# A change to a kernel

A Trainium2 kernel in Tile for eight cores. Each change is traced through the code before it is run; then its result is given, and at the end why.

## The inputs

From the reference program:

~~~python
kernel_name = 'mk_seq_postln_d1_jaxref_r8_859f54'
~~~

The reference program's inputs, by name, type and shape, before any split over the cores:

~~~text
L0_attn_x: bfloat16 [1, 2048, 128]
L0_attn_Wqkv: bfloat16 [1536, 128]
L0_attn_Wo: bfloat16 [128, 512]
L0_ffn_ln_g: bfloat16 [128]
L0_ffn_ln_b: bfloat16 [128]
L0_ffn_aw1: bfloat16 [128, 512]
L0_ffn_ab1: bfloat16 [512]
L0_ffn_aw2: bfloat16 [512, 128]
L0_ffn_ab2: bfloat16 [128]
L0_ffn_gate_w: bfloat16 [128, 6]
L0_ffn_gate_b: bfloat16 [6]
L0_ffn_ew1: bfloat16 [6, 128, 256]
L0_ffn_eb1: bfloat16 [6, 256]
L0_ffn_ew2: bfloat16 [6, 256, 128]
L0_ffn_eb2: bfloat16 [6, 128]
L0_ffn_gens: bfloat16 [4, 128, 128]
L0_ffn_gc_w: bfloat16 [256, 1]
L0_ffn_gc_b: bfloat16 [1]
~~~

## The kernel

This version passes the check below.

~~~python
import numpy as np
import ml_dtypes
from concourse import mybir
import concourse.bass as bass
from concourse.masks import make_identity
BF = mybir.dt.bfloat16
F32 = mybir.dt.float32
F32R = mybir.dt.float32r
I32 = mybir.dt.int32
U32 = mybir.dt.uint32
AF = mybir.ActivationFunctionType
OP = mybir.AluOpType
AX = mybir.AxisListType
ET = mybir.EngineType
T = 2048
D = 128
HD = 64
NEG = -1.0e30
EPS = 1e-5
SAFE = 70.0
LIM = 16.0 * SAFE
EPS2 = EPS * EPS / (1.0 + EPS)
KX = float(np.sqrt(128.0 / (1.0 + EPS)))
K1 = float(np.sqrt(128.0))
B_H = 0
B_AB = 2048
B_EX = 2200
B_EPS = 2976
B_G = 2980
B_W = 3008
CW = 648
def input_shard_spec():
    return {
        "L0_attn_Wqkv": (("core_a", "core_b", "hbm"), None),
        "L0_ffn_gens": (("core_a", "core_b"), None, None),
    }
def _tables():
    bf = ml_dtypes.bfloat16
    pos = np.arange(T, dtype=np.float32)[:, None]
    div = np.exp(np.arange(0, HD, 2, dtype=np.float32) * np.float32(-np.log(10000.0) / HD)).astype(np.float32)
    ang = (pos * div).astype(np.float32)
    pe = np.stack([np.sin(ang), np.cos(ang)], axis=-1).reshape(T, HD)
    pet = np.concatenate([pe.T, pe.T], axis=0)
    c = np.zeros((128, CW), np.float32)
    c[:, 0:128] = np.eye(128)
    s = np.arange(128)[:, None]
    t = np.arange(128)[None, :]
    c[:, 128:256] = np.where(t < s, 0.0, 1.0)
    c[:, 256:384] = np.eye(128) - 1.0 / 128.0
    c[:, 384:512] = np.where(t < s, NEG, 0.0)
    c[:64, 512:576] = 1.0
    c[64:, 576:640] = 1.0
    c[:, 640:648] = np.arange(8)[None, :]
    return np.concatenate([c, pet], axis=1).astype(bf)
def kernel(tc, ins, outs):
    nc = tc.nc
    P = 128
    x = ins["L0_attn_x"]
    out = outs[0]
    tab_d = nc.inline_tensor(_tables(), name="tab")
    pid = nc.sync.partition_id()
    groups = [list(range(8))]
    V = nc.vector
    stt = nc.vector.scalar_tensor_tensor
    mm = nc.tensor.matmul
    with (
        tc.sbuf_pool(name="sb", bufs=1) as sb,
        tc.sbuf_pool(name="wk", bufs=2) as wk,
        tc.sbuf_pool(name="pp", bufs=12) as ppool,
        tc.psum_pool(name="psS", bufs=2) as psS,
        tc.psum_pool(name="psO", bufs=2) as psO,
        tc.psum_pool(name="psM", bufs=2) as psM,
    ):
        with tc.manual_schedule(engines={ET.PE, ET.DVE, ET.Activation, ET.SP, ET.Pool}):
            wT = sb.tile([P, 320], BF, name="wT")
            xT = sb.tile([P, T], BF, name="xT")
            cst = sb.tile([P, CW + T], BF, name="cst")
            pet = cst[:, CW : CW + T]
            wq = sb.tile([96, 2, P], BF, name="wq")
            nc.sync.dma_start_transpose(out=xT[:, 0:512], in_=x[0, 0:512, :])
            nc.scalar.dma_start(out=wq[:], in_=ins["L0_attn_Wqkv"][:, :].rearrange("(n p) e -> p n e", p=96))
            nc.scalar.dma_start(out=pet[:, 0:512], in_=tab_d[:, CW : CW + 512])
            nc.sync.dma_start_transpose(out=xT[:, 512:1024], in_=x[0, 512:1024, :])
            nc.scalar.dma_start(out=pet[:, 512:1024], in_=tab_d[:, CW + 512 : CW + 1024])
            nc.sync.dma_start_transpose(out=xT[:, 1024:2048], in_=x[0, 1024:2048, :])
            nc.sync.dma_start(out=cst[:, 0:CW], in_=tab_d[:, 0:CW])
            nc.sync.dma_start(out=pet[:, 1024:2048], in_=tab_d[:, CW + 1024 : CW + 2048])
            nc.scalar.preload_act_table_set("exp_and_others")
            idt = sb.tile([P, P], BF, name="idt")
            make_identity(nc, idt[:])
            ident = idt[:]
            bz = sb.tile([P, B_W], BF, name="bz")
            nc.gpsimd.memset(bz[:], 0.0)
            nc.gpsimd.memset(bz[0:1, B_EPS : B_EPS + 1], float(np.sqrt(128.0 * EPS2)))
            nc.gpsimd.memset(bz[0:1, B_G : B_G + 8], NEG)
            spare = sb.tile([P, 12, 65], F32, name="spare")
            nc.gpsimd.memset(spare[:], 0.0)
            tri = cst[:, 128:256]
            cent = cst[:, 256:384]
            maskT = cst[:, 384:512]
            wz = sb.tile([P, 512], BF, name="wz")
            V.memset(wz[:], 0.0)
            selqk = sb.tile([P, P], BF, name="selqk")
            V.memset(selqk[:], 0.0)
            V.memset(selqk[0:64, 0:64], 1.0)
            V.memset(selqk[64:128, 64:128], 1.0)
            st_ = {}
            NSQ = 3
            def r32(name):
                return sb.tile([P, 256], F32R, name=name)
            gen = sb.tile([P, 256], BF, name="gen")
            nc.sync.dma_start(out=gen[:, 0:128], in_=ins["L0_ffn_gens"][0, :, :])
            nc.sync.dma_start_transpose(out=gen[:, 128:256], in_=ins["L0_ffn_gens"][0, :, :])
            B1 = r32("B1")
            nc.gpsimd.tensor_scalar(B1[:], gen[:], 1.0 / (1 << NSQ), None, OP.mult)
            idp = sb.tile([P, 256], F32, name="idp")
            nc.gpsimd.tensor_copy(idp[:, 0:128], ident)
            nc.gpsimd.tensor_copy(idp[:, 128:256], ident)
            BI = sb.tile([P, 256], F32, name="BI")
            nc.gpsimd.tensor_tensor(BI[:], B1[:], idp[:], OP.add)
            P1 = sb.tile([P, 256], F32, name="P1")
            nc.gpsimd.tensor_scalar(P1[:], B1[:], 0.25, None, OP.mult)
            nc.gpsimd.tensor_tensor(P1[:], P1[:], idp[:], OP.add)
            st_.update(B1=B1, BI=BI, P1=P1)
            a2T = sb.tile([P, 512], BF, name="a2T")
            nc.sync.dma_start_transpose(out=a2T[:], in_=ins["L0_ffn_aw2"][:, :])
            e2T = sb.tile([P, 1536], BF, name="e2T")
            e2v = ins["L0_ffn_ew2"][:, :, :].rearrange("e h d -> (e h) d")
            nc.sync.dma_start_transpose(out=e2T[:, 0:1024], in_=e2v[0:1024, :])
            nc.sync.dma_start_transpose(out=e2T[:, 1024:1536], in_=e2v[1024:1536, :])
            lsum = sb.tile([P, P], F32, name="lsum")
            V.memset(lsum[:], 0.0)
            V.memset(lsum[0:1, :], 1.0)
            V.memset(lsum[64:65, :], 1.0)
            ones = sb.tile([P, P], BF, name="ones")
            V.memset(ones[:], 1.0)
            va = sb.tile([P, 16, HD + 1], BF, name="va")
            V.memset(va[:, :, HD : HD + 1], 1.0)
            nhalf = sb.tile([P, 2], F32, name="nhalf")
            V.memset(nhalf[:], -0.5)
            u2 = [sb.tile([P, 129], F32, name=f"u2{h}") for h in range(2)]
            for h in range(2):
                nc.gpsimd.memset(u2[h][:, 128:129], float(np.sqrt(128.0 * EPS)))
            one1 = sb.tile([P, 1], F32, name="one1")
            V.memset(one1[:], 1.0)
            keep = sb.tile([P, 1], F32, name="keep")
            V.memset(keep[:], 1.0)
            pz = psM.tile([P, 512], F32, name="m")
            for _ in range(6):
                mm(pz[:], lhsT=wz[:, 0:128], rhs=wz[:], start=True, stop=True)
            pw = psS.tile([P, 2, 512], F32, name="s")[:, 0, :]
            for n in range(2):
                mm(pw[:, 96 * n : 96 * n + 96], lhsT=wq[:, n, :], rhs=ident[0:96, 0:96], start=True, stop=True)
            for _ in range(2):
                mm(pz[:], lhsT=wz[:, 0:128], rhs=wz[:], start=True, stop=True)
            V.tensor_copy(wT[:, 0:192], pw[:, 0:192])
            V.tensor_copy(wT[:, 192:256], wT[:, 64:128])
            V.tensor_copy(wT[:, 256:320], wT[:, 0:64])
            A = sb.tile([P, T], BF, name="A")
            B = sb.tile([P, T], BF, name="B")
            sq = sb.tile([P, T], BF, name="sq")
            nmx = sb.tile([P, 4], F32, name="nmx")
            run = sb.tile([P, 4], F32, name="run")
            sc = sb.tile([P, 3], F32, name="sc")
            flag = sb.tile([1, 1], I32, name="flag")
            pb_ = {}
            pa_ = {}
            def proj(c):
                cs = slice(512 * c, 512 * c + 512)
                a_ = psM.tile([P, 512], F32, name="m")[:]
                pa_[c] = a_
                mm(a_, lhsT=wT[:, 0:128], rhs=xT[:, cs], start=True, stop=False)
                mm(a_, lhsT=ident, rhs=pet[:, cs], start=False, stop=True)
            def projb(c):
                cs = slice(512 * c, 512 * c + 512)
                pb_[c] = psO.tile([P, 512], F32, name="o")
                mm(pb_[c][:], lhsT=wT[:, 192:320], rhs=xT[:, cs], start=True, stop=True)
            def aevac(c):
                cs = slice(512 * c, 512 * c + 512)
                if c < 2:
                    nc.scalar.activation(sq[:, cs], pa_[c], AF.Square)
                nc.scalar.activation(A[:, cs], pa_[c], AF.Identity)
            def badd(c):
                cs = slice(512 * c, 512 * c + 512)
                V.tensor_tensor(B[:, cs], pb_[c][:], pet[:, cs], OP.add)
            def swap(c):
                cs = slice(512 * c, 512 * c + 512)
                nc.sync.dma_start(out=B[0:64, cs], in_=A[64:128, cs])
                nc.sync.dma_start(out=B[64:128, cs], in_=A[0:64, cs])
            def square(c):
                cs = slice(512 * c, 512 * c + 512)
                V.tensor_tensor(sq[:, cs], A[:, cs], A[:, cs], OP.mult)
            pn_ = {}
            def bn(c):
                cs = slice(512 * c, 512 * c + 512)
                if c == 0:
                    pn = psS.tile([P, 2, 512], F32, name="s")[:, 0, :]
                else:
                    pn = psM.tile([P, 512], F32, name="m")[:]
                pn_[c] = pn
                mm(pn, lhsT=selqk[:], rhs=sq[:, cs], start=True, stop=True)
                V.tensor_reduce(nmx[:, c : c + 1], pn, AX.X, OP.max)
                if c > 0:
                    V.tensor_reduce(run[:, c : c + 1], nmx[:, 0 : c + 1], AX.X, OP.max)
            def bl(c):
                pn = pn_[c]
                src = nmx if c == 0 else run
                mm(pn[:, 0:1], lhsT=lsum[:], rhs=src[:, c : c + 1], start=True, stop=True)
                if c < 3:
                    V.tensor_scalar(sc[:, c : c + 1], pn[:, 0:1], LIM, 0.125, OP.is_le, OP.mult)
                else:
                    V.tensor_scalar(flag[:], pn[0:1, 0:1], LIM, None, OP.is_gt)
            pv_ = {}
            def v_mm(g):
                pv = psO.tile([P, 512], F32, name="o") if g == 0 else psM.tile([P, 512], F32, name="m")
                pv_[g] = pv
                for b in range(8):
                    bb = 8 * g + b
                    mm(pv[:, 64 * b : 64 * b + 64], lhsT=xT[:, 128 * bb : 128 * bb + 128], rhs=wT[:, 128:192], start=True, stop=True)
            def v_evac(g):
                src = pv_[g][:].rearrange("p (b d) -> p b d", d=64)
                dst = va[:, 8 * g : 8 * g + 8, 0:HD]
                V.tensor_copy(dst, src)
            an = [sb.tile([P, 8, HD], BF, name=f"an{h}") for h in range(2)]
            rcv = [sb.tile([P, 8, HD], BF, name=f"rcv{h}") for h in range(2)]
            def full(c):
                return [[(c, 2 * p, 0, 0), (c, 2 * p + 1, 0, 512)] for p in range(2 * c)]
            def diag(c):
                d = 4 * c
                return [(c, d, 0, 0), (c, d + 1, 1, 512), (c, d + 3, 3, 896)]
            po = {}
            stS = {}
            ptS = {}
            def qk(n_, piece):
                s_ = psS.tile([P, 2, 512], F32, name="s")
                sf = s_[:].rearrange("p a b -> p (a b)")
                for (c, sbk, off, pos) in piece:
                    n = 512 - 128 * off
                    h = pos // 512
                    k_ = (B if h == 0 else A)[64 * h : 64 * h + 64, 128 * sbk : 128 * sbk + 128]
                    q_ = (A if h == 0 else B)[64 * h : 64 * h + 64, 512 * c + 128 * off : 512 * c + 512]
                    mm(sf[:, pos : pos + n], lhsT=k_, rhs=q_, start=(pos % 512 == 0), stop=True, skip_group_check=True)
                for (c, sbk, off, pos) in piece:
                    if sbk >= 4 * c:
                        mm(sf[:, pos : pos + 128], lhsT=ident, rhs=maskT, start=False, stop=True, skip_group_check=True)
                stS[n_] = sf
            def ex(n_, piece, scale):
                tot = max(pos + 512 - 128 * off for (_, _, off, pos) in piece)
                pt = ppool.tile([P, 1024], BF, name="pt")
                nc.scalar.activation(pt[:, 0:tot], stS[n_][:, 0:tot], AF.Exp, scale=scale)
                ptS[n_] = pt
            def pv(n_, piece, chunk, last=False):
                first = chunk not in po
                if first:
                    po[chunk] = [psO.tile([P, 512], F32, name="o") for _ in range(2)]
                pt = ptS[n_]
                es = [e for e in piece if e[0] == chunk]
                for e in es:
                    (c, sbk, off, pos) = e
                    for tb in range(off, 4):
                        a = pos + 128 * (tb - off)
                        for h in range(2):
                            mm(
                                po[c][h][:, 65 * tb : 65 * tb + 65], lhsT=pt[64 * h : 64 * h + 64, a : a + 128],
                                rhs=va[64 * h : 64 * h + 64, sbk, :], start=first, stop=last and e is es[-1] and tb == 3, skip_group_check=True,
                            )
                        first = False
            def evac(c):
                p0, p1 = po[c]
                t1 = wk.tile([P, 260], F32, name="t1")
                if c < 1:
                    V.tensor_copy(t1[:], p1[:, 0:260])
                    V.tensor_tensor(t1[:], t1[:], p0[:, 0:260], OP.add)
                else:
                    stt(t1[:], p1[:, 0:260], keep[:], spare[:, 4 * c - 4 : 4 * c, :].rearrange("p a b -> p (a b)"), OP.mult, OP.add)
                    stt(t1[:], p0[:, 0:260], keep[:], t1[:], OP.mult, OP.add)
                yield
                tv = t1[:].rearrange("p (t d) -> p t d", d=65)
                rl = wk.tile([P, 4, 1], F32, name="rl")
                V.reciprocal(rl[:], tv[:, :, 64:65])
                V.tensor_tensor(an[c // 2][:, 4 * (c % 2) : 4 * (c % 2) + 4, :], tv[:, :, 0:64], rl[:].broadcast_to([P, 4, 64]), OP.mult)
            def exchange(h):
                with tc.collective(replica_groups=groups, shared_outs=[rcv[h][:]], sems=1) as cc:
                    (recv,) = cc.sems
                    cc.remote_dma_broadcast_einops(rcv[h][:], an[h][:], remote_sem=recv, rearrange="R p S f -> S p R f")
                    cc.wait_inc(recv, 16, acquire=[rcv[h][:]])
            lo, hi = slice(0, 128), slice(128, 256)
            def pair_mm(l0, r0, l1, r1):
                pe_ = psM.tile([P, 512], F32, name="m")
                mm(pe_[:, 0:128], lhsT=l0, rhs=r0, start=True, stop=True)
                mm(pe_[:, 128:256], lhsT=l1, rhs=r1, start=True, stop=True)
                return pe_[:, 0:256]
            def ex1():
                B1 = st_["B1"]
                B2 = r32("B2")
                V.tensor_copy(B2[:], pair_mm(B1[:, hi], B1[:, lo], B1[:, lo], B1[:, hi]))
                st_["B2"] = B2
            def ex2a():
                B1, B2, BI, P1 = st_["B1"], st_["B2"], st_["BI"], st_["P1"]
                B3 = r32("B3")
                V.tensor_copy(B3[:], pair_mm(B2[:, hi], B1[:, lo], B2[:, lo], B1[:, hi]))
                st_["B3"] = B3
            def ex2b():
                B2, B3, P1 = st_["B2"], st_["B3"], st_["P1"]
                Va = sb.tile([P, 256], F32, name="Va")
                stt(Va[:], B2[:], 1.0 / 20.0, P1[:], OP.mult, OP.add)
                Vt = r32("Vt")
                stt(Vt[:], B3[:], 1.0 / 120.0, Va[:], OP.mult, OP.add)
                st_["Vt"] = Vt
            def ex3():
                B2, BI = st_["B2"], st_["BI"]
                W = sb.tile([P, 256], F32, name="W")
                stt(W[:], B2[:], 0.5, BI[:], OP.mult, OP.add)
                st_["W"] = W
            def ex4():
                B3, Vt, W = st_["B3"], st_["Vt"], st_["W"]
                X = r32("X0")
                stt(X[:], pair_mm(B3[:, hi], Vt[:, lo], Vt[:, lo], B3[:, hi]), 1.0 / 6.0, W[:], OP.mult, OP.add)
                st_["X"] = X
            def exsq(i):
                X = st_["X"]
                X2 = r32(f"X{i}")
                V.tensor_copy(X2[:], pair_mm(X[:, hi], X[:, lo], X[:, lo], X[:, hi]))
                st_["X"] = X2
            it1 = [diag(0), [(0, 2, 2, 0)]] + full(1) + [diag(1), [(1, 6, 2, 0)]]
            it2 = full(2) + [diag(2), [(2, 10, 2, 0), (3, 14, 2, 256)]] + full(3) + [diag(3)]
            c1_ = [0, 0, 1, 1, 1, 1]
            def qk1(k):
                qk((1, k), it1[k])
            def ex1_(k):
                ex((1, k), it1[k], sc[:, c1_[k] : c1_[k] + 1])
            def pv1(k):
                pv((1, k), it1[k], c1_[k], last=k in (1, 5))
            def qk2(k):
                qk((2, k), it2[k])
            def ex2_(k):
                ex((2, k), it2[k], sc[:, 2:3] if k < 4 else 0.125)
            def pv2(k, c=None):
                c = (2 if k < 6 else 3) if c is None else c
                pv((2, k), it2[k], c, last=(k == 5 and c == 2) or k == 12)
            proj(0)
            aevac(0)
            projb(0)
            badd(0)
            proj(1)
            aevac(1)
            bn(0)
            projb(1)
            qk1(0)
            bl(0)
            badd(1)
            proj(2)
            ex1_(0)
            aevac(2)
            swap(2)
            bn(1)
            qk1(1)
            v_mm(0)
            ex1_(1)
            qk1(2)
            bl(1)
            ex1_(2)
            proj(3)
            aevac(3)
            swap(3)
            square(2)
            v_evac(0)
            qk1(3)
            ex1_(3)
            bn(2)
            pv1(0)
            square(3)
            qk1(4)
            ex1_(4)
            pv1(1)
            bl(2)
            qk1(5)
            list(evac(0))
            bn(3)
            ex1()
            ex1_(5)
            qk2(0)
            ex2_(0)
            qk2(1)
            ex2_(1)
            pv1(2)
            pv1(3)
            ex2a()
            qk2(2)
            ex2_(2)
            bl(3)
            ex2b()
            ex3()
            pv1(4)
            qk2(3)
            ex2_(3)
            pv1(5)
            wo = sb.tile([P, 512], BF, name="wo")
            nc.sync.dma_start(out=wo[:], in_=ins["L0_attn_Wo"][:, :])
            xTo = sb.tile([P, 2, P], BF, name="xTo")
            for h in range(2):
                nc.sync.dma_start(out=xTo[:, h, :], in_=xT[:, bass.ds(pid * 128 + h * 1024, 128)])
            rows = sb.tile([16, P], BF, name="rows")
            nc.sync.dma_start(out=rows[0:6, :], in_=ins["L0_ffn_eb2"][:, :])
            nc.sync.dma_start(out=rows[6:7, :], in_=ins["L0_ffn_ab2"][:].rearrange("(o f) -> o f", o=1))
            nc.sync.dma_start(out=rows[7:8, :], in_=ins["L0_ffn_ln_g"][:].rearrange("(o f) -> o f", o=1))
            nc.sync.dma_start(out=rows[8:9, :], in_=ins["L0_ffn_ln_b"][:].rearrange("(o f) -> o f", o=1))
            nc.sync.dma_start(out=rows[9:11, :], in_=ins["L0_ffn_gc_w"][:, :].rearrange("(o f) q -> o (f q)", o=2))
            aw1 = sb.tile([P, 512], BF, name="aw1")
            nc.sync.dma_start(out=aw1[:], in_=ins["L0_ffn_aw1"][:, :])
            ew1 = sb.tile([P, 6, 256], BF, name="ew1")
            nc.sync.dma_start(out=ew1[:], in_=ins["L0_ffn_ew1"][:, :, :].rearrange("e d h -> d e h"))
            gw = sb.tile([P, 8], BF, name="gw")
            V.memset(gw[:], 0.0)
            nc.sync.dma_start(out=gw[:, 0:6], in_=ins["L0_ffn_gate_w"][:, :])
            nc.sync.dma_start(out=bz[0:1, 0:512], in_=ins["L0_ffn_ab1"][:].rearrange("(o f) -> o f", o=1))
            nc.sync.dma_start(out=bz[0:1, 512:2048], in_=ins["L0_ffn_eb1"][:, :].rearrange("(o e) h -> o (e h)", o=1))
            nc.sync.dma_start(out=bz[0:1, B_G : B_G + 6], in_=ins["L0_ffn_gate_b"][:].rearrange("(o f) -> o f", o=1))
            gcb = sb.tile([1, 1], BF, name="gcb")
            nc.sync.dma_start(out=gcb[:], in_=ins["L0_ffn_gc_b"][:].rearrange("(o f) -> o f", o=1))
            rv = nc.values_load(flag[0:1, 0:1], engines=[ET.PE, ET.DVE, ET.Activation, ET.Pool, ET.SP])
            with tc.If(rv != 0):
                smt = sb.tile([P, T], F32, name="smt")
                nc.gpsimd.iota(smt[:], pattern=[[1, T]], base=0, channel_multiplier=-1, allow_small_or_imprecise_dtypes=True)
                res = sb.tile([P, 16, 65], F32, name="res")
                V.memset(res[:], 1.0)
                lim = sb.tile([P, 1], F32, name="lim")
                V.memset(lim[:], 0.0)
                qb = sb.tile([HD, P], BF, name="qb")
                sm = sb.tile([P, T], F32, name="sm")
                sx = sb.tile([P, T], BF, name="sx")
                pT = sb.tile([P, 16, P], BF, name="pT")
                sv = sb.tile([P, 8], F32, name="sv")
                with tc.For_i(0, 16, iteration_sync="reg_based") as b:
                    V.tensor_copy(qb[:], A[0:HD, bass.ds(b * 128, 128)])
                    V.tensor_scalar(sm[:], smt[:], lim[:], NEG, OP.is_gt, OP.mult)
                    for g in range(4):
                        sp_ = psM.tile([P, 512], F32, name="m")
                        mm(sp_[:], lhsT=qb[:], rhs=B[0:HD, 512 * g : 512 * g + 512], start=True, stop=True)
                        V.tensor_tensor(sm[:, 512 * g : 512 * g + 512], sm[:, 512 * g : 512 * g + 512], sp_[:], OP.add)
                    V.tensor_reduce(sv[:, 0:1], sm[:], AX.X, OP.max)
                    V.tensor_scalar(sv[:, 1:2], sv[:, 0:1], -0.125, None, OP.mult)
                    nc.scalar.activation(sx[:], sm[:], AF.Exp, bias=sv[:, 1:2], scale=0.125)
                    for g in range(4):
                        tp = psM.tile([P, 512], F32, name="m")
                        for j in range(4):
                            mm(tp[:, 128 * j : 128 * j + 128], lhsT=sx[:, 512 * g + 128 * j : 512 * g + 128 * j + 128], rhs=ident, start=True, stop=True)
                        V.tensor_copy(pT[:, 4 * g : 4 * g + 4, :].rearrange("p a b -> p (a b)"), tp[:])
                    ro = psM.tile([P, 512], F32, name="m")
                    for k in range(16):
                        mm(ro[:, 0:65], lhsT=pT[:, k, :], rhs=va[:, k, :], start=(k == 0), stop=(k == 15))
                    V.reciprocal(sv[:, 2:3], ro[:, 64:65])
                    V.tensor_scalar(res[:, bass.ds(b, 1), 0:64].rearrange("p o d -> p (o d)"), ro[:, 0:64], sv[:, 2:3], None, OP.mult)
                    V.tensor_scalar(lim[:], lim[:], 128.0, None, OP.add)
                V.tensor_copy(an[0][:, 0:4, :], res[:, 0:4, 0:64])
                V.tensor_copy(spare[:], res[:, 4:16, :])
                V.memset(keep[:], 0.0)
                nc.gpsimd.memset(A[0:64, 1536:2048], 0.0)
                nc.gpsimd.memset(B[64:128, 1536:2048], 0.0)
            list(evac(1))
            exchange(0)
            def prep_small():
                pc = psM.tile([P, 512], F32, name="m")
                mm(pc[:, 0:11], lhsT=rows[0:11, :], rhs=ident[0:11, 0:11], start=True, stop=True)
                colf = sb.tile([P, 16], F32, name="colf")
                V.tensor_copy(colf[:, 0:11], pc[:, 0:11])
                colb = sb.tile([P, 16], BF, name="colb")
                V.tensor_copy(colb[:, 0:11], pc[:, 0:11])
                gk = sb.tile([P, 1], F32, name="gk")
                V.tensor_scalar(gk[:], pc[:, 7:8], KX, None, OP.mult)
                ca = sb.tile([P, 130], BF, name="ca")
                nc.gpsimd.tensor_scalar(ca[:, 0:128], cent, -0.5, None, OP.mult)
                nc.gpsimd.tensor_scalar(ca[:, 128:129], colb[:, 9:10], 0.5, None, OP.mult)
                cb = sb.tile([P, 130], F32R, name="cb")
                nc.gpsimd.tensor_copy(cb[:, 0:128], cent)
                nc.gpsimd.tensor_copy(cb[:, 128:129], colf[:, 10:11])
                nc.gpsimd.tensor_copy(cb[:, 129:130], colf[:, 10:11])
                iota = sb.tile([P, 8], F32, name="iota")
                nc.gpsimd.tensor_copy(iota[:], cst[:, 640:648])
                st_.update(colf=colf, colb=colb, gk=gk, ca=ca, cb=cb, iota=iota)
            woT = sb.tile([P, 4, P], BF, name="woT")
            def prep_wo():
                ps = psM.tile([P, 512], F32, name="m")
                for j in range(4):
                    mm(ps[:, 128 * j : 128 * j + 128], lhsT=wo[:, 128 * j : 128 * j + 128], rhs=cent, start=True, stop=True)
                V.tensor_copy(woT[:].rearrange("p a b -> p (a b)"), ps[:])
            eall = sb.tile([P, 8, 256], BF, name="eall")
            def exlast():
                X = st_["X"]
                eb = sb.tile([P, 256], BF, name="eb")
                V.tensor_copy(eb[:], pair_mm(X[:, hi], X[:, lo], X[:, lo], X[:, hi]))
                with tc.collective(replica_groups=groups, shared_outs=[eall[:]], sems=1) as cc:
                    (recv,) = cc.sems
                    cc.remote_dma_broadcast_einops(eall[:], eb[:], remote_sem=recv, repeat="R p f -> S p R f")
                    cc.wait_inc(recv, 16, acquire=[eall[:]])
            RC = sb.tile([P, 129], BF, name="RC")
            def exR1():
                E = [eall[:, 2 * i, 0:128] for i in range(4)]
                ETr = [eall[:, 2 * i, 128:256] for i in range(4)]
                pr1 = psM.tile([P, 512], F32, name="m")
                mm(pr1[:, 0:128], lhsT=ETr[2], rhs=E[3], start=True, stop=True)
                mm(pr1[:, 128:256], lhsT=E[1], rhs=ETr[0], start=True, stop=True)
                r1 = r32("r1")
                V.tensor_copy(r1[:], pr1[:, 0:256])
                st_["r1"] = r1
            def exR2():
                r1 = st_["r1"]
                pr2 = psM.tile([P, 512], F32, name="m")
                mm(pr2[:, 0:128], lhsT=r1[:, 0:128], rhs=r1[:, 128:256], start=True, stop=True)
                RT = sb.tile([P, 128], F32R, name="RT")
                nc.scalar.activation(RT[:], pr2[:, 0:128], AF.Identity)
                st_["RT"] = RT
            def exR3():
                pr3 = psM.tile([P, 512], F32, name="m")
                mm(pr3[:, 0:130], lhsT=st_["RT"][:], rhs=st_["cb"][:], start=True, stop=True)
                nc.scalar.activation(RC[:], pr3[:, 0:129], AF.Identity, scale=0.25)
            w2 = sb.tile([P, 16, 129], BF, name="w2")
            def prep_a2(g):
                ps = psM.tile([P, 512], F32, name="m")
                for j in range(2):
                    k = 2 * g + j
                    mm(ps[:, 129 * j : 129 * j + 129], lhsT=a2T[:, 128 * k : 128 * k + 128], rhs=st_["ca"][:, 0:129], start=True, stop=True)
                if g == 1:
                    mm(ps[0:1, 260:389], lhsT=st_["colb"][:, 6:7], rhs=st_["ca"][:, 0:129], start=True, stop=True)
                V.tensor_copy(w2[:, 2 * g : 2 * g + 2, :].rearrange("p a b -> p (a b)"), ps[:, 0:258])
                if g == 1:
                    V.tensor_copy(bz[0:1, B_AB : B_AB + 128], ps[0:1, 260:388])
                    stt(bz[0:1, B_AB + 128 : B_AB + 129], gcb[:], 0.5, ps[0:1, 388:389], OP.mult, OP.add)
            def prep_e2(g):
                ps = (psM if g % 2 else psO).tile([P, 512], F32, name="m" if g % 2 else "o")
                for j in range(3):
                    k = 3 * g + j
                    mm(ps[:, 129 * j : 129 * j + 129], lhsT=e2T[:, 128 * k : 128 * k + 128], rhs=RC[:], start=True, stop=True)
                dst = w2[:, 4 + 3 * g : 7 + 3 * g, :].rearrange("p a b -> p (a b)")
                if g % 2 == 0:
                    nc.scalar.activation(dst, ps[:, 0:387], AF.Identity)
                else:
                    V.tensor_copy(dst, ps[:, 0:387])
            er = sb.tile([6, 129], BF, name="er")
            sel = sb.tile([6, 6, P], BF, name="sel")
            nc.gpsimd.tensor_copy(sel[:], idt[0:6, 0:6].rearrange("p (e o) -> p e o", o=1).broadcast_to([6, 6, P]))
            def prep_eb():
                ps = psM.tile([P, 512], F32, name="m")
                mm(ps[0:6, 0:129], lhsT=st_["colb"][:, 0:6], rhs=RC[:], start=True, stop=True)
                V.tensor_copy(er[:], ps[0:6, 0:129])
            pre_ = {}
            def pre(h):
                if h == 0:
                    pa = psM.tile([P, 512], F32, name="m")[:]
                    qa = [pa[:, 0:256], pa[:, 256:512]]
                else:
                    tt_ = psS.tile([P, 2, 512], F32, name="s")
                    py = tt_[:, 1, :]
                    qa = [tt_[:, 0, 0:256], psM.tile([P, 512], F32, name="m")[:, 0:256]]
                def resid():
                    mm(py[:, 128:129], lhsT=ones[:], rhs=bz[:, B_EPS : B_EPS + 1], start=True, stop=False, skip_group_check=True)
                    mm(py[:, 0:128], lhsT=xTo[:, h, :], rhs=cent, start=False, stop=False, skip_group_check=True)
                if h == 1:
                    resid()
                rv_ = rcv[h][:].rearrange("p r f -> p (r f)")
                for j in range(4):
                    mm(qa[j // 2][:, 128 * (j % 2) : 128 * (j % 2) + 128], lhsT=rv_[:, 128 * j : 128 * j + 128], rhs=ident,
                       start=True, stop=True, skip_group_check=True)
                aTt = [wk.tile([P, 2, P], BF, name=f"aT{j}") for j in range(2)]
                if h == 0:
                    V.tensor_copy(aTt[0][:].rearrange("p a b -> p (a b)"), qa[0])
                    V.tensor_copy(aTt[1][:].rearrange("p a b -> p (a b)"), qa[1])
                else:
                    V.tensor_copy(aTt[0][:].rearrange("p a b -> p (a b)"), qa[0])
                    nc.scalar.activation(aTt[1][:].rearrange("p a b -> p (a b)"), qa[1], AF.Identity)
                yield
                if h == 0:
                    py = psM.tile([P, 512], F32, name="m")[:]
                    resid()
                for j in range(4):
                    mm(py[:, 0:128], lhsT=aTt[j // 2][:, j % 2, :], rhs=woT[:, j, :], start=False, stop=(j == 3), skip_group_check=True)
                ss = wk.tile([P, 4], F32, name="ss")
                jk = wk.tile([P, 129], F32, name="jk")
                if h == 0:
                    yb = sb.tile([P, 129], F32, name="yb")
                    V.tensor_copy(yb[:], py[:, 0:129])
                    py = yb[:]
                    stt(jk[:], py, 1.0, py, OP.mult, OP.mult, accum_out=ss[:, 0:1])
                else:
                    nc.scalar.activation(jk[:], py[:, 0:129], AF.Square, accum_out=ss[:, 0:1])
                nc.gpsimd.tensor_tensor(ss[:, 1:2], ss[:, 0:1], nhalf[:, 0:1], OP.pow)
                nc.gpsimd.tensor_scalar(ss[:, 2:3], ss[:, 0:1], 128.0 * (EPS - EPS2), None, OP.add)
                nc.gpsimd.tensor_tensor(ss[:, 3:4], ss[:, 2:3], nhalf[:, 0:1], OP.pow)
                yield
                xh = wk.tile([P, P], BF, name="xh")
                nc.scalar.activation(xh[:], py[:, 0:128], AF.Identity, scale=ss[:, 1:2])
                yield
                px = psM.tile([P, 512], F32, name="m")[:, 0:128]
                mm(px, lhsT=xh[:], rhs=ident, start=True, stop=True, skip_group_check=True)
                xnT = wk.tile([P, P], BF, name="xnT")
                nc.scalar.activation(xnT[:], px, AF.Identity, scale=st_["gk"][:], bias=st_["colf"][:, 8:9])
                x1 = wk.tile([P, P], F32, name="x1")
                pre_[h] = (x1, xnT)
                yield
                V.tensor_scalar(x1[:], py[:, 0:128], ss[:, 3:4], 2.0 * K1, OP.mult, OP.mult)
            ob = [sb.tile([P, P], BF, name=f"ob{h}") for h in range(2)]
            oall = [sb.tile([P, 8, P], BF, name=f"oall{h}") for h in range(2)]
            pab_ = {}
            hid_ = {}
            ph_ = {}
            def ffn_fill(h, g, n=0):
                ph = psS.tile([P, 2, 512], F32, name="s")
                for _ in range(n):
                    mm(ph[:, 0, :], lhsT=wz[:, 0:128], rhs=wz[:], start=True, stop=True)
                for b in range(2):
                    for j in range(4):
                        k = 8 * g + 4 * b + j
                        mm(ph[:, b, 128 * j : 128 * j + 128], lhsT=bz[:, 128 * k : 128 * k + 128], rhs=ones[:], start=(j == 0), stop=False, skip_group_check=True)
                ph_[(h, g)] = ph
            def ffn_gate0(h):
                pab = psM.tile([P, 512], F32, name="m")
                pab_[h] = pab
                mm(pab[:, 0:129], lhsT=ones[:], rhs=bz[:, B_AB : B_AB + 129], start=True, stop=False, skip_group_check=True)
            pg_ = {}
            def ffn_gate1(h):
                pg = psM.tile([P, 512], F32, name="m")
                pg_[h] = pg
                mm(pg[:, 0:8], lhsT=ones[:], rhs=bz[:, B_G : B_G + 8], start=True, stop=False, skip_group_check=True)
                mm(pg[:, 0:8], lhsT=pre_[h][1][:], rhs=gw[:], start=False, stop=True, skip_group_check=True)
            def ffn_hid(h, g):
                xnT = pre_[h][1]
                if g == 0:
                    hid_[h] = wk.tile([P, 16, P], BF, name="hid")
                ph = ph_[(h, g)]
                for b in range(2):
                    for j in range(4):
                        k = 8 * g + 4 * b + j
                        if k < 4:
                            w_ = aw1[:, 128 * k : 128 * k + 128]
                        else:
                            w_ = ew1[:, (k - 4) // 2, 128 * ((k - 4) % 2) : 128 * ((k - 4) % 2) + 128]
                        mm(ph[:, b, 128 * j : 128 * j + 128], lhsT=w_, rhs=xnT[:], start=False, stop=(j == 3), skip_group_check=True)
                nc.scalar.activation(hid_[h][:, 8 * g : 8 * g + 8, :].rearrange("p a b -> p (a b)"), ph[:].rearrange("p a b -> p (a b)"), AF.Gelu)
            gt_ = {}
            def ffn_gate2(h):
                lg = pg_[h][:, 0:8]
                G = nc.gpsimd
                m8 = wk.tile([P, 8], F32, name="m8")
                V.max(m8[:], lg)
                ix = wk.tile([P, 8], U32, name="ix")
                V.max_index(ix[:], m8[:], lg)
                df = wk.tile([P, 1], F32, name="df")
                G.tensor_tensor(df[:], m8[:, 1:2], m8[:, 0:1], OP.subtract)
                ixf = wk.tile([P, 2], F32, name="ixf")
                G.tensor_copy(ixf[:], ix[:, 0:2])
                tA = wk.tile([P, 8], F32, name="tA")
                G.tensor_scalar(tA[:], st_["iota"][:], ixf[:, 0:1], None, OP.is_equal)
                tB = wk.tile([P, 8], F32, name="tB")
                G.tensor_scalar(tB[:], st_["iota"][:], ixf[:, 1:2], None, OP.is_equal)
                sA = wk.tile([P, 8], F32, name="sA")
                G.tensor_tensor(sA[:], tA[:], tB[:], OP.add)
                dA = wk.tile([P, 8], F32, name="dA")
                G.tensor_tensor(dA[:], tB[:], tA[:], OP.subtract)
                gt_[h] = (df, sA, dA)
            def ffn_gate3(h):
                df, sA, dA = gt_[h]
                th = wk.tile([P, 1], F32, name="th")
                nc.scalar.activation(th[:], df[:], AF.Tanh, scale=0.5)
                wv = wk.tile([P, 8], F32, name="wv")
                nc.gpsimd.tensor_scalar(wv[:], dA[:], th[:], None, OP.mult)
                nc.gpsimd.tensor_tensor(wv[:], wv[:], sA[:], OP.add)
                gt_[h] = wv
            acc_ = {}
            ua_ = {}
            def ffn_abelm(h):
                pab = pab_[h]
                for j in range(4):
                    mm(pab[:, 0:129], lhsT=hid_[h][:, j, :], rhs=w2[:, j, :], start=False, stop=(j == 3), skip_group_check=True)
            def ffn_abele(h):
                pab = pab_[h]
                acc = wk.tile([P, 129], F32, name="acc0")
                nc.scalar.activation(acc[:], pab[:, 0:129], AF.Identity)
                ua = wk.tile([P, P], F32, name="ua")
                nc.gpsimd.tensor_tensor(ua[:], pre_[h][0][:], acc[:, 0:128], OP.subtract)
                nc.gpsimd.tensor_tensor(ua[:], ua[:], acc[:, 0:128], OP.subtract)
                acc_[(h, 0)] = acc
                ua_[h] = ua
            pex_ = {}
            def ffn_ebias(h, g):
                pe_ = psM.tile([P, 512], F32, name="m") if g == 2 else psO.tile([P, 512], F32, name="o")
                pex_[(h, g)] = pe_
                for j in range(2):
                    mm(pe_[:, 129 * j : 129 * j + 129], lhsT=sel[:, 2 * g + j, :], rhs=er[:], start=(j == 0), stop=False, skip_group_check=True)
            def ffn_expm(h, g):
                ffn_ebias(h, g)
                pe_ = pex_[(h, g)]
                for j in range(2):
                    e = 2 * g + j
                    for k in range(2):
                        mm(pe_[:, 129 * j : 129 * j + 129], lhsT=hid_[h][:, 4 + 2 * e + k, :], rhs=w2[:, 4 + 2 * e + k, :], start=False, stop=(k == 1), skip_group_check=True)
            def ffn_expe(h, g):
                pe_ = pex_[(h, g)]
                for j in range(2):
                    e = 2 * g + j
                    a2 = wk.tile([P, 129], F32, name=f"acc{j}")
                    src = pe_[:, 129 * j : 129 * j + 129]
                    if e == 1:
                        nc.scalar.activation(a2[:], src, AF.Identity, scale=gt_[h][:, e : e + 1])
                    else:
                        stt(a2[:], src, gt_[h][:, e : e + 1], acc_[(h, j)][:], OP.mult, OP.add)
                    acc_[(h, j)] = a2
            def ffn_out(h):
                ua = ua_[h]
                a0, a1 = acc_[(h, 0)], acc_[(h, 1)]
                zt = wk.tile([P, 1], F32, name="zt")
                nc.scalar.activation(zt[:], a0[:, 128:129], AF.Tanh, bias=a1[:, 128:129])
                acc = wk.tile([P, 128], F32, name="accs")
                V.tensor_tensor(acc[:], a0[:, 0:128], a1[:, 0:128], OP.add)
                z1 = wk.tile([P, 1], F32, name="z1")
                nc.scalar.activation(z1[:], zt[:], AF.Identity, bias=one1[:])
                yield
                stt(u2[h][:, 0:128], acc[:, 0:128], z1[:], ua[:], OP.mult, OP.add)
                s2 = wk.tile([P, 2], F32, name="s2")
                jk = wk.tile([P, 129], F32, name="jk")
                if h == 0:
                    nc.scalar.activation(jk[:], u2[h][:], AF.Square, accum_out=s2[:, 0:1])
                else:
                    stt(jk[:], u2[h][:], 1.0, u2[h][:], OP.mult, OP.mult, accum_out=s2[:, 0:1])
                nc.gpsimd.tensor_tensor(s2[:, 1:2], s2[:, 0:1], nhalf[:, 0:1], OP.pow)
                yield
                V.tensor_scalar(ob[h][:], u2[h][:, 0:128], s2[:, 1:2], K1, OP.mult, OP.mult)
            def gather(h):
                with tc.collective(replica_groups=groups, shared_outs=[oall[h][:]], sems=1) as cc:
                    yield
                    (recv,) = cc.sems
                    cc.remote_dma_broadcast_einops(oall[h][:], ob[h][:], remote_sem=recv, repeat="R p f -> S p R f")
                    cc.wait_inc(recv, 16, acquire=[oall[h][:]])
                nc.sync.dma_start(out=out[0, 1024 * h : 1024 * h + 1024, :].rearrange("(r p) e -> p r e", p=P), in_=oall[h][:])
            pg0 = pre(0)
            nx = lambda g: next(g, None)
            q_ = lambda k: (qk2(k), ex2_(k))
            v_ = pv2
            q_(4)
            q_(5)
            ex4()
            v_(0)
            q_(6)
            v_mm(1)
            v_evac(1)
            exsq(1)
            q_(7)
            v_(1)
            q_(8)
            exsq(2)
            v_(2)
            v_(3)
            prep_small()
            q_(9)
            v_(4)
            exlast()
            v_(5, 2)
            ev2 = evac(2)
            next(ev2)
            q_(10)
            prep_wo()
            nx(pg0)
            q_(11)
            v_(5, 3)
            v_(6)
            q_(12)
            v_(7)
            nx(pg0)
            v_(8)
            v_(9)
            exR1()
            v_(10)
            list(ev2)
            v_(11)
            v_(12)
            list(evac(3))
            exchange(1)
            warm = wk.tile([P, 1], F32, name="warm")
            nc.scalar.activation(warm[:], keep[:], AF.Gelu)
            nx(pg0)
            exR2()
            nx(pg0)
            ffn_fill(0, 0)
            exR3()
            ffn_hid(0, 0)
            ffn_fill(0, 1)
            ffn_hid(0, 1)
            ffn_gate1(0)
            ffn_gate2(0)
            prep_a2(0)
            prep_e2(1)
            prep_e2(0)
            prep_a2(1)
            pg1 = pre(1)
            nx(pg1)
            prep_e2(2)
            ffn_gate3(0)
            prep_e2(3)
            nx(pg1)
            prep_eb()
            nx(pg0)
            ffn_fill(1, 0)
            ffn_gate0(0)
            ffn_abelm(0)
            ffn_expm(0, 0)
            nx(pg1)
            nx(pg1)
            nx(pg1)
            ffn_abele(0)
            ffn_fill(1, 1)
            ffn_expe(0, 0)
            ffn_gate1(1)
            ffn_gate2(1)
            ffn_hid(1, 0)
            ffn_gate3(1)
            ffn_hid(1, 1)
            ffn_expm(0, 1)
            ffn_expe(0, 1)
            ffn_expm(0, 2)
            ffn_expe(0, 2)
            o0 = ffn_out(0)
            nx(o0)
            ffn_gate0(1)
            ffn_abelm(1)
            ffn_abele(1)
            ffn_expm(1, 0)
            ffn_expe(1, 0)
            ga0 = gather(0)
            next(ga0)
            nx(o0)
            ffn_expm(1, 1)
            ffn_expe(1, 1)
            nx(o0)
            list(ga0)
            ga1 = gather(1)
            next(ga1)
            ffn_expm(1, 2)
            ffn_expe(1, 2)
            o1 = ffn_out(1)
            nx(o1)
            nx(o1)
            nx(o1)
            list(ga1)
~~~

## The check

Each version is built for the chip and then run in the instruction-level simulator with its race detector on. The run must end, and the outputs must be finite and agree with the reference within bounds. A version can fail by a data race, a semaphore race, a deadlock, NaN or inf, wrong values, a read of memory that it has not written, or a refusal by the build. The simulator fills memory that was never written with NaN and refuses most reads of bytes that still belong to an earlier tile. Tile gives a tile its slot at its first write; tiles of one tag take their slots in the order in which the code first writes them, while other ready work may be reordered; a deadlock over slots is found when the kernel is built. The race detector takes semaphore waits and drains, with what follows from them, as order. Queue order serves between TensorE's matmuls and transposes, except in the row-tile case below; on another engine it does not order a compute instruction's write after an earlier compute instruction's read, whatever the distance. It also counts as data races, when nothing orders them, two engines on one PSUM bank and 32-partition quadrant, reads included; two matmuls from different row tiles of one tiling mode into one bank and quadrant; and two Pool instructions in which different Q7 cores both read or both write the same 16 partitions, the cores being counted from each operand's start partition. A wait on an engine's compute instruction covers its earlier compute instructions. Most reads of SBUF or PSUM bytes last written under another tensor's name are refused, padding included.

## Change 1, to the kernel above

~~~diff
--- before.py
+++ after.py
@@ -673,7 +673,7 @@
                     mm(pab[:, 0:129], lhsT=hid_[h][:, j, :], rhs=w2[:, j, :], start=False, stop=(j == 3), skip_group_check=True)
             def ffn_abele(h):
                 pab = pab_[h]
-                acc = wk.tile([P, 129], F32, name="acc0")
+                acc = wk.tile([P, 129], F32, name=f"acc{h}0")
                 nc.scalar.activation(acc[:], pab[:, 0:129], AF.Identity)
                 ua = wk.tile([P, P], F32, name="ua")
                 nc.gpsimd.tensor_tensor(ua[:], pre_[h][0][:], acc[:, 0:128], OP.subtract)
@@ -693,16 +693,16 @@
                     e = 2 * g + j
                     for k in range(2):
                         mm(pe_[:, 129 * j : 129 * j + 129], lhsT=hid_[h][:, 4 + 2 * e + k, :], rhs=w2[:, 4 + 2 * e + k, :], start=False, stop=(k == 1), skip_group_check=True)
+            def ffn_expe1(h):
+                a2 = wk.tile([P, 129], F32, name=f"acc{h}1")
+                nc.scalar.activation(a2[:], pex_[(h, 0)][:, 129:258], AF.Identity, scale=gt_[h][:, 1:2])
+                acc_[(h, 1)] = a2
             def ffn_expe(h, g):
                 pe_ = pex_[(h, g)]
-                for j in range(2):
+                for j in range(2 if g else 1):
                     e = 2 * g + j
-                    a2 = wk.tile([P, 129], F32, name=f"acc{j}")
-                    src = pe_[:, 129 * j : 129 * j + 129]
-                    if e == 1:
-                        nc.scalar.activation(a2[:], src, AF.Identity, scale=gt_[h][:, e : e + 1])
-                    else:
-                        stt(a2[:], src, gt_[h][:, e : e + 1], acc_[(h, j)][:], OP.mult, OP.add)
+                    a2 = wk.tile([P, 129], F32, name=f"acc{h}{j}")
+                    stt(a2[:], pe_[:, 129 * j : 129 * j + 129], gt_[h][:, e : e + 1], acc_[(h, j)][:], OP.mult, OP.add)
                     acc_[(h, j)] = a2
             def ffn_out(h):
                 ua = ua_[h]
@@ -778,15 +778,15 @@
             nc.scalar.activation(warm[:], keep[:], AF.Gelu)
             nx(pg0)
             exR2()
+            ffn_fill(0, 0)
             nx(pg0)
-            ffn_fill(0, 0)
+            ffn_fill(0, 1)
             exR3()
             ffn_hid(0, 0)
-            ffn_fill(0, 1)
-            ffn_hid(0, 1)
+            prep_a2(0)
             ffn_gate1(0)
             ffn_gate2(0)
-            prep_a2(0)
+            ffn_hid(0, 1)
             prep_e2(1)
             prep_e2(0)
             prep_a2(1)
@@ -803,26 +803,28 @@
             ffn_abelm(0)
             ffn_expm(0, 0)
             nx(pg1)
+            ffn_expe1(0)
             nx(pg1)
             nx(pg1)
             ffn_abele(0)
+            ffn_expm(0, 1)
+            ffn_gate1(1)
+            ffn_hid(1, 0)
             ffn_fill(1, 1)
             ffn_expe(0, 0)
-            ffn_gate1(1)
             ffn_gate2(1)
-            ffn_hid(1, 0)
             ffn_gate3(1)
             ffn_hid(1, 1)
-            ffn_expm(0, 1)
             ffn_expe(0, 1)
             ffn_expm(0, 2)
-            ffn_expe(0, 2)
-            o0 = ffn_out(0)
-            nx(o0)
             ffn_gate0(1)
             ffn_abelm(1)
             ffn_abele(1)
             ffn_expm(1, 0)
+            ffn_expe1(1)
+            ffn_expe(0, 2)
+            o0 = ffn_out(0)
+            nx(o0)
             ffn_expe(1, 0)
             ga0 = gather(0)
             next(ga0)
~~~

### Trace

1. The hunks, in order.
- `ffn_abele`: the `wk` tag changes from `acc0` to `acc{h}0`, shape [128,129] F32.
- New `ffn_expe1(h)`: ACT reads columns 129:258 of `pex_[(h, 0)]` (tag `o`), scaled by `gt_[h][:, 1:2]`, into tag `acc{h}1`.
- `ffn_expe`: for g=0 only j=0 runs; for g=1 and 2 both run, all with `stt`.
- First schedule hunk: `ffn_fill(0, 0)` and `ffn_fill(0, 1)` (tag `s`) move ahead; `prep_a2(0)` (tag `m`) goes before `ffn_gate1(0)`; `ffn_hid(0, 1)` goes after `ffn_gate2(0)`.
- Second schedule hunk: `ffn_expe1(0)` is inserted; `ffn_expm(0, 1)`, `ffn_gate1(1)` and `ffn_hid(1, 0)` come before `ffn_fill(1, 1)`; `ffn_expe(0, 2)` and the first step of `ffn_out(0)` move behind `ffn_expm(1, 0)` and `ffn_expe1(1)`.

2. Does the accumulator arithmetic keep every expert? The old loop used ACT without an addend for e=1 and `stt` for 0, 2, 3, 4, 5. The new chain for j=0 is `ffn_abele`, then e=0, 2, 4; for j=1 it is `ffn_expe1` (e=1), then e=3, 5. The six experts each appear once, and 129:258 is the slice that j=1 had. Values are unchanged.

3. Are the Python dictionaries filled before use? `gt_[0]` becomes `wv` in `ffn_gate3(0)`, ahead of `ffn_expe1(0)`. `pex_[(0, 0)]` is set by `ffn_expm(0, 0)`, also ahead. For h=1, `ffn_gate3(1)` and `ffn_expm(1, 0)` precede `ffn_expe1(1)`. `acc_[(0, 0)]` is set by `ffn_abele(0)` before `ffn_expe(0, 0)`, and `acc_[(1, 0)]` by `ffn_abele(1)` before `ffn_expe(1, 0)`. `ffn_gate1(1)` and `ffn_hid(1, 0)` need `pre_[1]`, set by the fourth `nx(pg1)`; that is the second of the two adjacent calls' first, before them. `ffn_hid(0, 0)` needs `pre_[0]`, set by the `nx(pg0)` after `exR2()`. All defined.

4. Accumulator slots, two per tag. `acc00` is written by `ffn_abele(0)` (slot 0), e=0 (slot 1), e=2 (slot 0), e=4 (slot 1). The third needs the first one's readers: the two Pool subtractions into `ua` and the e=0 `stt`, all emitted earlier. The fourth needs only the e=2 `stt`, earlier on DVE. `acc01` has three writes, and the third follows the first's reader e=3. The `acc1*` tags repeat this. Had the tags stayed shared, `ffn_abele(1)` would now be written while batch 0's accumulators are pending; the split tags remove that coupling.

5. Space: two more tags of 2 × 516 bytes, about 2 KiB. A rough total of `sb` (about 113 KiB), `wk` and the 24 KiB of `pt` is near 160 KiB against about 208 KiB usable. Growth is small.

6. Tag `s`, two slots. The last `qk2(12)` tile is read by `ex2_(12)`, emitted long before, so both `ffn_fill(0, 0)` and `ffn_fill(0, 1)` find slots without waiting on later work. Next comes `tt_` of `pre(1)`: it takes the slot freed by the GELU in `ffn_hid(0, 0)`, earlier in the code. `ffn_fill(1, 0)` takes the one freed by the GELU of `ffn_hid(0, 1)`; that call moved but is still before `pre(1)`. `ffn_fill(1, 1)` needs `tt_` (last reader the `x1` `tensor_scalar` of the fifth `nx(pg1)`) or `ph_[(1, 0)]` (GELU). Both are emitted before it and neither depends on it.

7. Tag `m`, first hunk. First writes: `pr2`, `px`, `pr3`, a2(0), `pg` of h=0, e2(1), a2(1), then the half of `qa`. `pr3` needs `pr2` read by `RT` on ACT; `RT` waits only for `pr2`'s matmul. a2(0) and `pg` need `xnT` and `RC` on ACT, both before the GELU of `ffn_hid(0, 0)`. e2(1) needs a2(0)'s DVE copy, ahead of `V.max(m8[:], lg)`. a2(1) needs `max_index` on DVE, whose matmul is ahead on PE. Could moving `ffn_hid(0, 1)` hold a slot? It uses tag `s`, whose bank was filled already, so no cycle.

8. Tag `m`, second hunk. First writes: eb, `pab` 0, `px` of h=1, `pg` of h=1, `pex_[(0, 2)]`, `pab` 1, `pex_[(1, 2)]`. `pab` 0 is read by `ffn_abele(0)` on ACT after `xnT`; `px` needs eb's slot, freed by the `er` copy. `pg` and `pex_[(0, 2)]` take the slots of `px` and `pab` 0, both with readers emitted. `pab` 1 now arrives while `pex_[(0, 2)]` is still unread. Does it deadlock? The other slot held `pg`, last read by `ffn_gate2(1)` on DVE, which precedes `ffn_gate0(1)`. It gets that slot. `pex_[(1, 2)]` follows `ffn_expe(0, 2)` and `ffn_abele(1)`, so either slot serves.

9. Tag `o`. Order: e2(0), e2(2), `pex` (0,0), (0,1), (1,0), (1,1). (0,1) is now opened before (0,0) is fully read: it takes e2(2)'s slot, freed by ACT's `Identity`. (1,0) needs both `ffn_expe1(0)` and the DVE e=0 `stt`; both are emitted earlier. (1,1) needs `ffn_expe(0, 1)`, earlier too.

10. Can the engine queues cross? ACT runs `xh`(1), `ffn_expe1(0)`, `xnT`(1), `acc00`. `ffn_expe1(0)` waits for PE's `ffn_expm(0, 0)`, which precedes the `px` matmul on PE, and PE's `px` waits on `xh`, ahead on ACT. DVE runs `x1`(1), e=0, `ffn_gate2(1)`; the last waits for `ffn_gate1(1)` on PE, which waits for `xnT`(1). Then PE reaches `ffn_fill(1, 1)`, waiting at most for DVE's `x1`. ACT's `ffn_expe1(1)` waits for PE's `ffn_expm(1, 0)`, which waits for hid(1,0), hid(1,1) GELUs and DVE e=0 for its slot; all are earlier. No cycle.

11. PSUM collisions. ACT's e=1 read and DVE's e=0 read hit one bank of `pex_[(h, 0)]`; the Trainium skill's PSUM page counts read against read as a collision. Both name the same tile, and Tile orders two engines on one bank within a tensor, so the semaphore follows the traced order, ACT first. Other pairs of two engines are in distinct tiles live together, hence in distinct banks, or in one tile, where Tile orders them too, or in tiles that take one slot in turn, where the later tile's write waits for the earlier tile's last use.

12. Accumulation bits: in code order `pab` 1 is opened and closed while `pex_[(0, 2)]` is still unread, in another bank. Each fill starts with `start=(j == 0)` on its own bank and later columns overwrite clear bits. The moved `ffn_fill(0, 1)` changes no bank-local order.

13. `ffn_out(0)` later: `ua` has two allocations only, one per h; `zt`, `accs`, `jk` and `s2` are within reach of emitted readers. `a0`, `a1` are the e=4 and e=5 tiles, and `ob[0]` is still written before `list(ga0)` sends it. The collective's enclosed calls are unchanged.

14. Weighing: the riskiest new access is `pab` 1 opened while `pex_[(0, 2)]` is unread; it closes on `V.max_index(ix[:], m8[:], lg)` of `ffn_gate2(1)`, emitted before. The shared bank of e=0 and e=1 closes by Tile's bank ordering. No fault was found, so the forecast is a pass.

Verdict before the run: it passes the check (chance of passing: 93 in 100).

### Result

The version passed the check.

## Why change 1 passed

A near version deadlocked:

~~~text
concourse.bass_interp.DeadlockException: Deadlock detected!
Tile acc0_1193 (needed by I-1194, InstTensorScalarPtr from kernel.py::705) is waiting for a slot of tag 'acc0' (without tag= or offset=, a tile's tag is its name) of pool 'wk' (bufs=2); all of that tag's slots are held by acc0_1162, acc0_1179.
If the tiles on a line above must be live at the same time, raise bufs= for their tag or give some of them another tag.
Core 0, ins I-1196, InstTensorScalarPtr from kernel.py::705 deadlocked waiting for instruction I-1194, InstTensorScalarPtr from kernel.py::705 to start in instruction I-1196
[cut]
~~~

From that version to this one:

~~~diff
--- before.py
+++ after.py
@@ -674,5 +674,5 @@
             def ffn_abele(h):
                 pab = pab_[h]
-                acc = wk.tile([P, 129], F32, name="acc0")
+                acc = wk.tile([P, 129], F32, name=f"acc{h}0")
                 nc.scalar.activation(acc[:], pab[:, 0:129], AF.Identity)
                 ua = wk.tile([P, P], F32, name="ua")
@@ -695,5 +695,5 @@
                         mm(pe_[:, 129 * j : 129 * j + 129], lhsT=hid_[h][:, 4 + 2 * e + k, :], rhs=w2[:, 4 + 2 * e + k, :], start=False, stop=(k == 1), skip_group_check=True)
             def ffn_expe1(h):
-                a2 = wk.tile([P, 129], F32, name="acc1")
+                a2 = wk.tile([P, 129], F32, name=f"acc{h}1")
                 nc.scalar.activation(a2[:], pex_[(h, 0)][:, 129:258], AF.Identity, scale=gt_[h][:, 1:2])
                 acc_[(h, 1)] = a2
@@ -702,5 +702,5 @@
                 for j in range(2 if g else 1):
                     e = 2 * g + j
-                    a2 = wk.tile([P, 129], F32, name=f"acc{j}")
+                    a2 = wk.tile([P, 129], F32, name=f"acc{h}{j}")
                     stt(a2[:], pe_[:, 129 * j : 129 * j + 129], gt_[h][:, e : e + 1], acc_[(h, j)][:], OP.mult, OP.add)
                     acc_[(h, j)] = a2
~~~

The easiest place to break is the moved `ffn_expe(0, 2)`. Batch 1's `ffn_abele(1)` is now emitted before it, so batch 0's partial sum is still unread when batch 1's begins.

With one tag `acc0` and two slots, the writes in code order are `ffn_abele(0)`, e=0, e=2, `ffn_abele(1)`, then e=4. When e=4 needs a slot, one is held by the e=2 tile, whose reader is that same e=4 `stt`. The other is held by the `ffn_abele(1)` tile, whose last reader, `ffn_expe(1, 0)`, comes later. Nothing can free a slot.

That fits the message: `acc0_1193`, needed by I-1194, an `InstTensorScalarPtr`, waits while `acc0_1162` and `acc0_1179` hold the tag. Those two are the e=2 and `ffn_abele(1)` tiles: the tiles of `ffn_abele(0)` and e=0 are freed by readers earlier in the code, and of the `stt`s that write tag `acc0` only e=4's comes after both holders and before `ffn_expe(1, 0)`.

`name=f"acc{h}0"` and `name=f"acc{h}{j}"` keep it right. Tag `acc00` now has only batch 0's four writes, and e=4 needs the e=0 tile's slot, already freed by e=2. `acc1` had the same shape (`ffn_expe1(0)`, e=3, `ffn_expe1(1)`, e=5); that it would also block alone was not run.

The rule comes from the message and its tag and `bufs` wording. The starting kernel shared the tags, but there `ffn_expe(0, 2)` preceded `ffn_abele(1)`.

On a chip. No chip run of this version is shown, and a pass in the simulator leaves that open.

The trace in hindsight. The forecast was right. Step 4 decided it: it counted four writes of `acc00` and three of `acc01` in two slots each, and said the shared tag would let `ffn_abele(1)` be "written while batch 0's accumulators are pending". It did not spell out that the e=4 `stt` would then wait for a slot held by its own input. Some details are off, and none changes a finding. Step 10 has `ffn_expm(1, 0)` wait for both GELUs of batch 1, but it reads chunks 4 to 7 of `hid`, which only the GELU of `ffn_hid(1, 0)` writes. Step 5's 113 KiB for `sb` is nearer 110 KiB: the printed tiles come to about 113,000 bytes. Step 3's wording is garbled: the fourth `nx(pg1)` is the first of the two adjacent calls. The recount agrees for the two extra 2 × 516-byte tags, the `s`, `m` and `o` slots and the `acc` chains; the `m` list leaves out `prep_e2(3)`, between `pre(1)` and `prep_eb`, which changes no finding. The pass settles the doubt over slot cycles at the build, and the one over the shared bank of e=0 and e=1 in the simulator only.

To carry over. When a schedule change interleaves two batches whose accumulation chains share a tag, list that tag's first writes in code order and check that each new tile finds a slot not held by its own input or by a tile read only later.
